# A change to a kernel

A Trainium2 kernel in raw Bass. Each change is traced through the code before it is run; then its result is given, and at the end why.

## The inputs

From the reference program:

~~~python
kernel_name = 'mk_cond_seq_d2_seqx_r2_6e005e'
~~~

The reference program's inputs, by name, type and shape:

~~~text
x: float32 [2, 2048, 512]
cond_1024: float32 [2, 512]
mask_BxSxSx11_ik0: int32 [2, 2048, 2048, 11]
L0_cond_Wq: float32 [512, 512]
L0_cond_bq: float32 [512]
L0_cond_Wk: float32 [512, 512]
L0_cond_bk: float32 [512]
L0_cond_Wv: float32 [512, 512]
L0_cond_bv: float32 [512]
L0_cond_Wo: float32 [512, 512]
L0_cond_bo: float32 [512]
L0_cond_Wln1: float32 [512, 1024]
L0_cond_bln1: float32 [1024]
L0_cond_Wln2: float32 [512, 1024]
L0_cond_bln2: float32 [1024]
L0_cond_W1: float32 [512, 2048]
L0_cond_b1: float32 [2048]
L0_cond_W2: float32 [2048, 512]
L0_cond_b2: float32 [512]
L1_cond_W_self: float32 [512, 1024]
L1_cond_b_self: float32 [512]
L1_cond_w_bias: float32 [11]
L1_cond_b_bias: float32 []
L1_cond_Wq: float32 [2, 512, 512]
L1_cond_bq: float32 [2, 512]
L1_cond_Wk: float32 [2, 512, 512]
L1_cond_bk: float32 [2, 512]
L1_cond_Wout: float32 [2, 16, 32, 512]
L1_cond_bout: float32 [2, 512]
~~~

## The kernel

This version passes the check below. Parts that the changes do not touch are left out, as marked.

~~~python
from contextlib import ExitStack
import numpy as np
import concourse.bass as bass
from concourse import mybir
F32 = mybir.dt.float32
F32R = mybir.dt.float32r
I32 = mybir.dt.int32
ALU = mybir.AluOpType
ACT = mybir.ActivationFunctionType
AX = mybir.AxisListType
B, S, D = 2, 2048, 512
H, HD = 16, 32
FF = 4 * D
NK = D // 128
NG, L = 20, 11
NEG = 9000000000000000.0
EPS = 1e-5
SCALE = 1.0 / float(np.sqrt(HD))
CH = 512
NCH = S // CH
VW = 560
TRI = ((0, 0), (0, 1), (1, 0))
HG = ((0, 6), (6, 5), (11, 5))
class Sig:
    def __init__(self, sem):
        self.sem, self.n = sem, 0
class Prog:
    def __init__(self, nc, ctx):
        self.nc, self.ctx = nc, ctx
        self.q = {"pe": nc.tensor, "act": nc.scalar, "dve": nc.vector, "pool": nc.gpsimd, "sp": nc.sync}
        self.seen = {}
        self.sigs = []
    def sig(self, name):
        self.sigs.append(Sig(self.ctx.enter_context(self.nc.semaphore(name))))
        return self.sigs[-1]
    def barrier(self):
        for eng in self.q:
            self.wait(eng, *[(s, s.n) for s in self.sigs])
    def wait(self, eng, *marks):
        for m in marks:
            if m is not None and self.seen.get((eng, m[0]), 0) < m[1]:
                self.seen[(eng, m[0])] = m[1]
                self.q[eng].wait_ge(m[0].sem, m[1])
    def op(self, eng, fn, sig=None, after=(), k=1):
        self.wait(eng, *after)
        ins = fn(self.q[eng])
        if sig is None:
            return None
        ins.then_inc(sig.sem, k)
        sig.n += k
        return (sig, sig.n)
    def dma(self, eng, dst, src, sig, after=()):
        return self.op(eng, lambda e: e.dma_start(dst, src), sig, after, 16)
def program(nc, a, stages="ABC"):
    qk_d = nc.dram_tensor("qk_d", [B, 4, D, S], F32, kind="Internal").ap()
    v_d = nc.dram_tensor("v_d", [B * S, D], F32, kind="Internal").ap()
    ao_d = nc.dram_tensor("ao_d", [B * S, D], F32, kind="Internal").ap()
    x2_d = nc.dram_tensor("x2_d", [B * S, D], F32, kind="Internal").ap()
    x3_d = nc.dram_tensor("x3_d", [B * S, D], F32, kind="Internal").ap()
    x_d = a["x"].rearrange("b s d -> (b s) d")
    out_d = a["out"].rearrange("b s d -> (b s) d")
    ctx = ExitStack()
    with ctx:
        p = Prog(nc, ctx)
        def sbt(cx, name, shape, dt=F32):
            return cx.enter_context(nc.sbuf_tensor(name, shape, dt))
        def place(name, shape, at, dt=F32):
            return nc.alloc_sbuf_tensor_at(name, shape, dt, offset=at)
        ps = ctx.enter_context(nc.psum_tensor("ps", [128, 8, 512], F32))
        ident = sbt(ctx, "ident", [128, 128])
        sc1 = sbt(ctx, "sc1", [128, 2, 2, NK, B])
        mhalf = sbt(ctx, "mhalf", [128, NK])
        bst = sbt(ctx, "bst", [128, NK, 6])
        mv = sbt(ctx, "mv", [128, 2, NK, 2])
        ve = sbt(ctx, "ve", [128, 2, NK])
        rstd = sbt(ctx, "rstd", [128, 2, NK])
        s_cd = p.sig("s_cd")
        ones_ready = p.op("pool", lambda e: e.memset(mhalf[:, :], -0.5), p.sig("s_mh"))
        s_ssp, s_ssv = p.sig("s_ssp"), p.sig("s_ssv")
        with ExitStack() as cx:
            wln = sbt(cx, "wln", [128, 2, NK, 2 * D])
            condT = sbt(cx, "condT", [128, NK, B])
            bln = sbt(cx, "bln", [128, 2, 8])
        s_wln = [p.sig(f"s_wln{i}") for i in range(2)]
        ss_ready = [None, None]
        def load_ss(i):
            nm = "12"[i]
            p.dma("sp", bln[:, i, :], a["bln" + nm + "c"], s_wln[i])
            if i == 0:
                p.dma("sp", condT[:, :, :], a["condT"].rearrange("(k p) b -> p k b", p=128), s_wln[i])
            p.dma("sp", wln[:, i, :, :], a["Wln" + nm].rearrange("(k p) n -> p k n", p=128), s_wln[i])
        def scale_shift(i):
            loaded = (s_wln[i], s_wln[i].n)
            for n in range(8):
                for k in range(NK):
                    m = p.op("pe", lambda e: e.matmul(
                        ps[:, 7, 32 * i + 2 * n:32 * i + 2 * n + 2], wln[:, i, k, 128 * n:128 * n + 128],
                        condT[:, k, :], start=(k == 0), stop=(k == NK - 1)),
                        s_ssp if k == NK - 1 else None, after=[loaded])
            for n in range(8):
                half, k = n // NK, n % NK
                ss_ready[i] = p.op("dve", lambda e: e.tensor_scalar(
                    sc1[:, i, half, k, :], ps[:, 7, 32 * i + 2 * n:32 * i + 2 * n + 2],
                    bln[:, i, n:n + 1], 1.0 - half, ALU.add, ALU.add), s_ssv, after=[m])
        load_ss(0)
        ident_ready = p.dma("sp", ident[:, :], a["c_ident"], s_cd)
        s_st, s_ag, s_ve, s_rs, s_xn = (p.sig(n) for n in ("s_st", "s_ag", "s_ve", "s_rs", "s_xn"))
        s_tp, s_hf, s_hh, s_hl = (p.sig(n) for n in ("s_tp", "s_hf", "s_hh", "s_hl"))
        class Front:
            def __init__(self, cx, tag, which, src):
                self.xin = sbt(cx, "xin" + tag, [128, NK, D])
                self.hf = sbt(cx, "hf" + tag, [128, 2, CH])
                self.hp = [sbt(cx, f"hp{tag}{i}", [128, 2, NK, CH], F32R) for i in range(2)]
                self.s_x = p.sig("s_xi" + tag)
                self.which, self.src = which, src
                self.read = None
                self.bank_free = [None, None]
                self.hf_free = [None, None]
                self.hp_free = [None, None]
                self.ready = {}
            def load(self, ci):
                self.x_ready = p.dma("sp", self.xin[:, :, :],
                                     self.src[CH * ci:CH * ci + CH, :].rearrange("(t p) d -> p t d", p=128),
                                     self.s_x, after=[self.read])
            def norm(self, ci):
                s = ci % 2
                for t in range(NK):
                    m = p.op("dve", lambda e, t=t: e.bn_stats(bst[:, t, :], self.xin[:, t, :]), s_st,
                             after=[self.x_ready])
                p.wait("dve", m)
                for t in range(NK):
                    m = p.op("dve", lambda e, t=t: e.bn_aggr(mv[:, s, t, :], bst[:, t, :]), s_ag)
                m = p.op("pool", lambda e: e.tensor_scalar(ve[:, s, :], mv[:, s, :, 1], EPS, None, ALU.add),
                         s_ve, after=[m])
                m = p.op("pool", lambda e: e.tensor_tensor(rstd[:, s, :], ve[:, s, :], mhalf[:, :], ALU.pow),
                         s_rs, after=[m, ones_ready])
                p.wait("dve", m)
                for t in range(NK):
                    self.x_normed = p.op("dve", lambda e, t=t: e.tensor_scalar(
                        self.xin[:, t, :], self.xin[:, t, :], mv[:, s, t, 0:1], rstd[:, s, t:t + 1],
                        ALU.subtract, ALU.mult), s_xn)
            def turn(self, ci, banks, ks=range(NK)):
                b = ci // NCH
                for k in ks:
                    bank = banks[k % 2]
                    for t in range(NK):
                        m = p.op("pe", lambda e, t=t, k=k, bank=bank: e.transpose(
                            ps[:, bank, 128 * t:128 * t + 128], self.xin[:, t, 128 * k:128 * k + 128], ident[:, :]),
                            s_tp if t == NK - 1 else None,
                            after=[self.x_normed, ident_ready, self.bank_free[k % 2]])
                    self.read = m
                    hf = self.hf[:, k % 2, :]
                    w = self.which
                    m = p.op("act", lambda e, k=k, bank=bank, hf=hf: e.activation(
                        hf, ps[:, bank, :], ACT.Identity, bias=sc1[:, w, 1, k, b:b + 1],
                        scale=sc1[:, w, 0, k, b:b + 1]), s_hf, after=[m, ss_ready[w], self.hf_free[k % 2]])
                    self.bank_free[k % 2] = m
                    hp = self.hp[ci % 2]
# ... lines 159 to 165 left out
        def split_weights(cx, tag, src, ktiles, n, tmp, free):
            parts = sbt(cx, "w" + tag, [128, 2, ktiles, n], F32R)
            v = src.rearrange("(k p) n -> p k n", p=128)
            for k in range(ktiles):
                j = k % len(free)
                t = tmp[:, j, 0:n]
                m = p.dma("sp", t, v[:, k, :], free[j][0], after=[free[j][1]])
                m2 = p.op("act", lambda e, k=k, t=t: e.activation(parts[:, 0, k, :], t, ACT.Copy), s_wh, after=[m])
                m = p.op("dve", lambda e, k=k, t=t: e.tensor_tensor(
                    parts[:, 1, k, :], t, parts[:, 0, k, :].bitcast(F32), ALU.subtract), s_wm, after=[m2])
                free[j][1] = m
            return parts, m
        cxA = ExitStack()
        NU = B * (H // 4) * NCH
        ksb = [sbt(cxA, "ks0", [128, 4, S], F32R), None]
        qsb = sbt(cxA, "qs", [128, 4, 4, CH], F32R)
        nmp = sbt(cxA, "nmp", [128, 16, 4])
        nm = sbt(cxA, "nm", [128, 16])
        nmr = sbt(cxA, "nmr", [16, 2, 128], F32R)
        s_ko = p.sig("s_ko")
        def pad_rows(t):
            for r0, r1, val in ((96, 128, 0.0),) + (((96, 98, 1.0),) if t is not qsb else ()):
                m = p.op("pool", lambda e: e.memset(t[r0:r1].bitcast(F32), val), s_ko)
                p.wait("pool", m)
            return m
        kones = [None, None]
        qzero = [None]
        s_kd = [p.sig(f"s_kd{i}") for i in range(2)]
        s_qd = [p.sig(f"s_qd{i}") for i in range(4)]
# ... lines 195 to 202 left out
        def load_k(w, stored, rs=(0, 1, 2)):
            b, f = w // 4, 128 * (w % 4)
            for r in rs:
                part = (2, 3, 2)[r]
                k_ready[w] = p.dma("sp", ksb[w % 2][32 * r:32 * r + 32, :, :].bitcast(F32),
                                   qk_d[b, part, f:f + 128, :].rearrange("(h e) s -> e h s", e=HD), s_kd[w % 2],
                                   after=[k_free[w % 2], kones[w % 2], *stored])
        def load_q(v, stored):
            w, qc = divmod(v, NCH)
            b, f = w // 4, 128 * (w % 4)
            for r, part in enumerate((0, 0, 1)):
                q_ready[v] = p.dma("sp", qsb[32 * r:32 * r + 32, v % 4, :, :].bitcast(F32),
                                   qk_d[b, part, f:f + 128, CH * qc:CH * qc + CH].rearrange("(h e) s -> e h s", e=HD),
                                   s_qd[v % 4], after=[q_free[v % 4], qzero[0], *stored])
        def max_bank():
            mb_ring.append(mb_ring.pop(0))
            return mb_ring[-1]
        def max_stream():
            for v in range(NU):
                w = v // NCH
                for n in range(64):
                    hq, kc = divmod(n, 4)
                    hh, qt = divmod(hq, 4)
                    i = max_bank()
                    m = p.op("pe", lambda e: e.matmul(
                        ps[:, i, :], qsb[0:96, v % 4, hh, 128 * qt:128 * qt + 128],
                        ksb[w % 2][0:96, hh, CH * kc:CH * kc + CH], start=True, stop=True), s_mm,
                        after=[q_ready[v], k_ready[w], mb_free[i]])
                    mb_free[i] = last = p.op("dve", lambda e: e.tensor_reduce(
                        nmp[:, hq, kc:kc + 1], ps[:, i, :], AX.X, ALU.max, negate=True), s_mr,
                        after=[m, nm_read[0]])
                    yield
                nm_read[0] = m = p.op("dve", lambda e: e.tensor_reduce(nm[:, :], nmp[:, :, :], AX.X, ALU.min), s_nm,
                                      after=[last])
                yield
                i = max_bank()
                m = p.op("pe", lambda e: e.transpose(ps[0:16, i, 0:128], nm[:, :], ident[:, :]), s_nt,
                         after=[m, mb_free[i]])
                m = p.op("dve", lambda e: e.tensor_copy(nmr[:, 0, :], ps[0:16, i, 0:128]), s_nh,
                         after=[m, nmr_free[0]])
                mb_free[i] = m = p.op("dve", lambda e: e.tensor_tensor(
                    nmr[:, 1, :], ps[0:16, i, 0:128], nmr[:, 0, :].bitcast(F32), ALU.subtract), s_nh, after=[m])
                for r in range(2):
                    nmr_free[0] = rows_ready[v] = p.dma(
                        "sp", qsb[96 + r:97 + r, v % 4, :, :].bitcast(F32), nmr[:, r, :].bitcast(F32), s_md,
                        after=[m, qzero[0]])
                yield
        maxima = max_stream()
        def pump(n):
            for _ in range(n):
                next(maxima, None)
        s_qo = [p.sig(f"s_qo{i}") for i in range(8)]
        s_qm, s_qh, s_ql, s_vm, s_ve2 = (p.sig(n) for n in ("s_qm", "s_qh", "s_ql", "s_vm", "s_ve2"))
        with ExitStack() as cx:
            bvB = sbt(cx, "bvB", [128, D])
            bqk = sbt(cx, "bqk", [128, 2, NK])
            fr = Front(cx, "a", 0, x_d)
            fr.load(0)
            tmp = sbt(cx, "wtmpa", [128, 4, D])
            free = [[p.sig(f"s_wt{j}"), None] for j in range(4)]
            fr.norm(0)
            wq, m_wq = split_weights(cx, "q", a["Wq"], NK, D, tmp, free)
            scale_shift(0)
            fr.turn(0, (0, 1))
            s_bd = p.sig("s_bd")
            p.dma("sp", bvB[:, :], a["bv"].rearrange("(a n) -> a n", a=1).broadcast_to([128, D]), s_bd)
            p.dma("sp", bqk[:, 0, :], a["bqc"], s_bd)
            biases = p.dma("sp", bqk[:, 1, :], a["bkc"], s_bd)
            wk, m_wk = split_weights(cx, "k", a["Wk"], NK, D, tmp, free)
            wv, m_wv = split_weights(cx, "v", a["Wv"], NK, D, tmp, free)
            load_ss(1)
            st = sbt(cx, "st", [128, 8, CH], F32R)
            vst = sbt(cx, "vst", [128, 4, D])
            s_vd = [p.sig(f"s_vd{i}") for i in range(4)]
            vst_free = [None] * 4
            bank_free = [None] * 8
            st_free = [None] * 8
            st_read = [None] * 8
            nst = 0
            nb = 0
            for ci in range(B * NCH):
                b, c = divmod(ci, NCH)
                if ci == 1:
                    scale_shift(1)
                    p.wait("pool", ss_ready[1], s_ssp and (s_ssp, s_ssp.n))
                    kones[0] = pad_rows(ksb[0])
                    qzero[0] = pad_rows(qsb)
                hp = fr.hp[ci % 2]
                if ci + 1 < B * NCH:
                    fr.load(ci + 1)
                    fr.norm(ci + 1)
                for j in range(2 * NK):
                    w, m_w, col = (wq, m_wq, j) if j < NK else (wk, m_wk, j - NK)
                    bank = 2 + nb % 4
                    nb += 1
                    if ci == NCH and j in (1, 3, 5):
                        load_k(0, stored0, (j // 2,))
                    if ci == NCH and j in (6, 7) or ci == NCH + 2 and j == 0:
                        load_q(j - 6 if j else 2, stored0)
                    if 3 <= j < 7 and ci + 1 < B * NCH:
                        fr.turn(ci + 1, (0, 1), (j - 3,))
                    for i, (x, y) in enumerate(TRI):
                        for k in range(NK):
                            if k == 1 and ci > NCH:
                                pump(1)
                            m = p.op("pe", lambda e, bank=bank, w=w, col=col, x=x, y=y, k=k, i=i, hp=hp: e.matmul(
                                ps[:, bank, :], w[:, x, k, 128 * col:128 * col + 128], hp[:, y, k, :],
                                start=(i == 0 and k == 0), stop=(i == 2 and k == NK - 1)),
                                s_qm if i == 2 and k == NK - 1 else None,
                                after=[m_w, fr.ready[ci], bank_free[bank]])
                    r0, r1 = nst % 8, (nst + 1) % 8
                    nst += 2
                    bias = bqk[:, j // NK, col:col + 1]
                    mh = p.op("act", lambda e, bank=bank, r0=r0, bias=bias: e.activation(
                        st[:, r0, :], ps[:, bank, :], ACT.Identity, bias=bias), s_qh,
                        after=[m, biases, st_free[r0], st_read[r0]])
                    ml = p.op("dve", lambda e, bank=bank, r0=r0, r1=r1, bias=bias: e.scalar_tensor_tensor(
                        out=st[:, r1, :], in0=ps[:, bank, :], scalar=bias, in1=st[:, r0, :].bitcast(F32),
                        op0=ALU.add, op1=ALU.subtract), s_ql, after=[m, mh, st_free[r1]])
                    bank_free[bank] = st_read[r0] = ml
                    for r, part, mm in ((r0, 0, mh), (r1, 1, ml)):
                        st_free[r] = p.dma("sp", qk_d[b, 2 * (j // NK) + part, 128 * col:128 * col + 128,
                                                     CH * c:CH * c + CH], st[:, r, :].bitcast(F32), s_qo[r], after=[mm])
                for t in range(NK):
                    bank = 2 + nb % 4
                    nb += 1
                    for i, (x, y) in enumerate(TRI):
                        for k in range(NK):
                            if k == 1 and ci > NCH:
                                pump(1)
                            m = p.op("pe", lambda e, bank=bank, t=t, x=x, y=y, k=k, i=i, hp=hp: e.matmul(
                                ps[:, bank, :], hp[:, x, k, 128 * t:128 * t + 128], wv[:, y, k, :],
                                start=(i == 0 and k == 0), stop=(i == 2 and k == NK - 1)),
                                s_vm if i == 2 and k == NK - 1 else None,
                                after=[m_wv, bank_free[bank]])
                    mv_ = bank_free[bank] = p.op("dve", lambda e, bank=bank, t=t: e.tensor_tensor(
                        vst[:, t, :], ps[:, bank, :], bvB[:, :], ALU.add), s_ve2, after=[m, biases, vst_free[t]])
                    rows0 = CH * ci + 128 * t
                    vst_free[t] = p.dma("sp", v_d[rows0:rows0 + 128, :], vst[:, t, :], s_vd[t], after=[mv_])
                fr.hp_free[ci % 2] = m
                if ci == NCH - 1:
                    stored0 = list(st_free)
        p.barrier()
        with ExitStack() as cx:
            ksb[1] = sbt(cx, "ks1", [128, 4, S], F32R)
            vq = sbt(cx, "vq", [128, 2, S // 128, 128])
            pt = sbt(cx, "pt", [128, 4, 2, 2 * CH])
# ... lines 350 to 358 left out
            (s_s, s_e, s_pv, s_po, s_pa, s_av, s_as, s_ab, s_sb, s_at, s_rc, s_an) = (
                p.sig(n) for n in ("s_s", "s_e", "s_pv", "s_po", "s_pa", "s_av", "s_as", "s_ab", "s_sb", "s_at",
                                   "s_rc", "s_an"))
            ones_r = p.op("pool", lambda e: e.memset(ones[:, :], 1.0), p.sig("s_on"))
            p.wait("pool", ones_r)
            kones[1] = pad_rows(ksb[1])
            vq_free, vq_ready = [None, None], {}
            def load_v(w):
                b, f = w // 4, 128 * (w % 4)
                vq_ready[w] = p.dma("sp", vq[:, w % 2, :, :],
                                    v_d[S * b:S * b + S, f:f + 128].rearrange("(t p) e -> p t e", p=128),
                                    s_vq[w % 2], after=[vq_free[w % 2]])
# ... lines 371 to 374 left out
            def scores(g, hh):
                v, kt = divmod(g, 16)
                w = v // NCH
                i = st_next[0] = (st_next[0] + 1) % 3
                m = p.op("pe", lambda e: e.matmul(
                    ps[:, i, :], ksb[w % 2][:, hh, 128 * kt:128 * kt + 128], qsb[:, v % 4, hh, :],
                    start=True, stop=True), s_s,
                    after=[q_ready[v], k_ready[w], rows_ready[v], kones[w % 2], st_free[i]])
                q_free[v % 4] = k_free[w % 2] = m
                c0 = CH * (hh % 2)
                st_free[i] = exp_done[g, hh] = p.op("act", lambda e: e.activation(
                    pt[:, g % 4, hh // 2, c0:c0 + CH], ps[:, i, :], ACT.Exp, scale=SCALE), s_e,
                    after=[m, *pt_free.get((g % 4, hh // 2), ())])
            av_free, as_free, pa_free = [None], [None], [None, None]
# ... lines 389 to 391 left out
            def values(g):
                v, kt = divmod(g, 16)
                w = v // NCH
                for hh in range(4):
                    m = p.op("pe", lambda e: e.matmul(
                        ps[32 * hh:32 * hh + 32, 4, :], vq[:, w % 2, kt, 32 * hh:32 * hh + 32],
                        pt[:, g % 4, hh // 2, CH * (hh % 2):CH * (hh % 2) + CH], start=(kt == 0), stop=(kt == 15)),
                        s_pv if hh == 3 else None, after=[exp_done[g, 3], vq_ready[w], av_free[0]])
                if kt == 15:
                    vq_free[w % 2] = m
# ... lines 402 to 405 left out
            KPB = (2, 3, 6, 9, 12)
            EXTRA = (0, 4, 8, 10)
            pb = {}
            def ones_rows(src, start, stop, *after):
                for r in range(4):
                    c0 = CH * (r // 2) + 256 * (r % 2)
                    m = p.op("pe", lambda e: e.matmul(
                        ps[32 * r:32 * r + 32, 5, 0:256], ones[:, :], src[:, c0:c0 + 256], start=start, stop=stop),
                        s_po if r == 3 else None, after=[ones_r, as_free[0], *after])
                return m
            def sums(g, used):
                v, kt = divmod(g, 16)
                pt_free[g % 4, 1] = (used,)
                if kt not in KPB:
                    m = ones_rows(pt[:, g % 4, 1, :], kt == 0, kt == 15)
                    pt_free[g % 4, 1] = (m,)
                if kt == 14:
                    pb["free"] = ones_rows(paccb[:, :], False, False, pb["sum"])
                if kt == 15:
                    as_free[0] = p.op("act", lambda e: e.activation(accs[:, v % 2, 0:256], ps[:, 5, 0:256], ACT.Copy),
                                      s_as, after=[m, accs_free[v % 2]])
                pt_free[g % 4, 0] = (used,)
                if kt == 0:
                    return
                a0 = pt[:, (g - 1) % 4, 0, :] if kt == 1 else pacc[:, v % 2, :]
                m = p.op("pool", lambda e: e.tensor_tensor(pacc[:, v % 2, :], a0, pt[:, g % 4, 0, :], ALU.add),
                         s_pa, after=[exp_done[g, 1], pa_free[v % 2], pacc_done.get(g - 1)])
                pacc_done[g] = m
                pt_free[g % 4, 0] = (used, m)
                if kt == 1:
                    pt_free[(g - 1) % 4, 0] = (*pt_free[(g - 1) % 4, 0], m)
                if kt in KPB[1:]:
                    b0 = pt[:, (g - 1) % 4, 1, :] if kt == KPB[1] else paccb[:, :]
                    pb["sum"] = m = p.op("pool", lambda e: e.tensor_tensor(
                        paccb[:, :], b0, pt[:, g % 4, 1, :], ALU.add), s_pa,
                        after=[exp_done[g, 3], pb.get("free"), pb.get("sum")])
                    pt_free[g % 4, 1] = (used, m)
                    if kt == KPB[1]:
                        pt_free[(g - 1) % 4, 1] = (*pt_free[(g - 1) % 4, 1], m)
            def sums_end(v):
                i = max_bank()
                for r in range(4):
                    c0 = CH * (r // 2) + 256 * (r % 2)
                    m = p.op("pe", lambda e: e.matmul(
                        ps[32 * r:32 * r + 32, i, 0:256], ones[:, :], pacc[:, v % 2, c0:c0 + 256],
                        start=True, stop=True), s_ab if r == 3 else None,
                        after=[pacc_done[16 * v + 15], mb_free[i]])
                pa_free[v % 2] = m
                mb_free[i] = p.op("act", lambda e: e.activation(
                    accs[:, v % 2, 256:512], ps[:, i, 0:256], ACT.Copy), s_sb, after=[m])
                return mb_free[i]
            def turn_sums(v, copied):
                i = max_bank()
                for t in range(4):
                    m = p.op("pe", lambda e: e.transpose(ps[:, i, 128 * t:128 * t + 128],
                                                         accs[:, v % 2, 128 * t:128 * t + 128], ident[:, :]),
                             s_at if t == 3 else None, after=[as_free[0], copied, mb_free[i]])
                accs_free[v % 2] = m
                mb_free[i] = p.op("dve", lambda e: e.reciprocal(
                    rs[:, :], ps[:, i, :].rearrange("p (g e) -> p g e", e=32)[:, :, 0]), s_rc,
                    after=[m, rs_read[0]])
                return mb_free[i]
            def turn_values(v, divisors):
                w, qc = divmod(v, NCH)
                i = max_bank()
                for t in range(4):
                    m = p.op("pe", lambda e: e.transpose(ps[:, i, 128 * t:128 * t + 128],
                                                         accv[:, v % 2, 128 * t:128 * t + 128], ident[:, :]),
                             s_at if t == 3 else None, after=[av_free[0], mb_free[i]])
                accv_free[v % 2] = m
                r5 = rs[:, :].rearrange("p (a s j x) -> p a s j x", a=2, s=2, j=2)
                vv = ps[:, i, :].rearrange("p (x s h e) -> p x s h e", x=2, s=2, e=HD)
                p.wait("dve", m, divisors, aop_free[w % 2])
                for pr in range(2):
                    for x in range(2):
                        dst = aop[:, w % 2, 4 * qc + 2 * x:4 * qc + 2 * x + 2, 64 * pr:64 * pr + 64]
                        m = p.op("dve", lambda e: e.tensor_tensor(
                            dst.rearrange("p s (j e) -> p s j e", e=HD), vv[:, x, :, 2 * pr:2 * pr + 2, :],
                            r5[:, 1 - pr, :, :, x].unsqueeze(3).to_broadcast([128, 2, 2, HD]), ALU.mult), s_an)
                mb_free[i] = rs_read[0] = m
                if qc == NCH - 1:
                    b, f = w // 4, 128 * (w % 4)
                    aop_free[w % 2] = p.dma(
                        "sp", ao_d[S * b:S * b + S, f:f + 128].rearrange("(t p) e -> p t e", p=128),
                        aop[:, w % 2, :, :], s_ao[w % 2], after=[m])
            mb_ring.append(3)
            load_v(0)
            while 0 not in rows_ready:
                pump(1)
            for hh in range(4):
                scores(0, hh)
            for g in range(16 * NU):
                v, kt = divmod(g, 16)
                if g % 64 == 0 and v + NCH < NU:
                    load_k(v // NCH + 1, [])
                    load_v(v // NCH + 1)
                if kt == 0 and v + 3 < NU:
                    load_q(v + 3, [])
                if g + 1 < 16 * NU:
                    while (g + 1) // 16 not in rows_ready:
                        pump(1)
                for hh in range(4):
                    if kt == 3 and hh == 1 and v:
                        divisors = turn_sums(v - 1, copied)
                    elif kt == 5 and hh == 1 and v:
                        turn_values(v - 1, divisors)
                    else:
                        pump(1)
                    if g + 1 < 16 * NU:
                        scores(g + 1, hh)
                used = values(g)
                if kt in EXTRA:
                    pump(1)
                sums(g, used)
                if kt == 1 and v:
                    copied = sums_end(v - 1)
            print('A2 top', nc.sbuf_base, nc.sbuf_top)
            turn_values(NU - 1, turn_sums(NU - 1, sums_end(NU - 1)))
        p.barrier()
        cxA.close()
        s_a3 = [p.sig(f"s_a3{i}") for i in range(4)]
        s_x3 = [p.sig(f"s_x3{i}") for i in range(4)]
        s_x2 = [p.sig(f"s_x2{i}") for i in range(4)]
        s_ot, s_oh, s_ol, s_om, s_ob, s_oo = (p.sig(n) for n in ("s_ot", "s_oh", "s_ol", "s_om", "s_ob", "s_oo"))
        cxB = ExitStack()
        NF = FF // 128
        at1 = (nc.sbuf_base + 31) // 32 * 32
        at2 = at1 + 65536
        w1 = sbt(cxB, "w1", [128, 4, 2, NK, 512], F32R)
        w2 = sbt(cxB, "w2", [128, 4, 2, 4, D], F32R)
        with ExitStack() as cx:
            wtb = sbt(cx, "wtb", [128, 4, D])
            s_wv = [p.sig(f"s_wv{j}") for j in range(4)]
            wt_free = [None] * 4
            v1 = a["W1"].rearrange("(k p) n -> p k n", p=128)
            v2 = a["W2"].rearrange("(k p) n -> p k n", p=128)
            ff_loaded = {}
            def load_ff(n):
                if n < 16:
                    k, c0 = divmod(n, 4)
                    src = v1[:, k, 512 * c0:512 * c0 + 512]
                else:
                    src = v2[:, n - 16, :]
                ff_loaded[n] = p.dma("sp", wtb[:, n % 4, :], src, s_wv[n % 4], after=[wt_free[n % 4]])
            def split_ff(n):
                if n < 16:
                    k, c0 = divmod(n, 4)
                    dh, dl = (w1[:, c0, x, k, :] for x in range(2))
                else:
                    dh, dl = (w2[:, n // 4 - 4, x, n % 4, :] for x in range(2))
                t, j = wtb[:, n % 4, :], n % 4
                mh = p.op("act", lambda e: e.activation(dh, t, ACT.Copy), s_wh, after=[ff_loaded[n]])
                wt_free[j] = p.op("dve", lambda e: e.tensor_tensor(dl, t, dh.bitcast(F32), ALU.subtract), s_wm,
                                  after=[mh])
                return wt_free[j]
            boB = sbt(cx, "boB", [128, D])
            tmp = sbt(cx, "wtmpo", [128, 4, D])
            s_bo = p.sig("s_bo")
            bo_ready = p.dma("sp", boB[:, :], a["bo"].rearrange("(a n) -> a n", a=1).broadcast_to([128, D]), s_bo)
            free = [[p.sig(f"s_wu{j}"), None] for j in range(4)]
            wo, m_wo = split_weights(cx, "o", a["Wo"], NK, D, tmp, free)
            ao = sbt(cx, "ao", [128, 4, D])
# ... lines 568 to 570 left out
            NT = B * S // 128
# ... lines 572 to 574 left out
            def a3_load(t):
                j = t % 4
                ar[t] = p.dma("sp", ao[:, j, :], ao_d[128 * t:128 * t + 128, :], s_a3[j], after=[ao_free[j]])
                xrr[t] = p.dma("sp", xr[:, j, :], x_d[128 * t:128 * t + 128, :], s_x3[j], after=[xr_free[j]])
            def a3_turn(t):
                j, r = t % 4, t % 3
                for k in range(NK):
                    m = p.op("pe", lambda e, k=k: e.transpose(
                        ps[:, r, 128 * k:128 * k + 128], ao[:, j, 128 * k:128 * k + 128], ident[:, :]),
                        s_ot if k == 3 else None, after=[ar[t], tb_free[r]])
                ao_free[j] = m
                mh = p.op("act", lambda e: e.activation(aT[:, r, 0, :], ps[:, r, :], ACT.Copy), s_oh,
                          after=[m, aT_free[r]])
                tr[t] = tb_free[r] = p.op("dve", lambda e: e.tensor_tensor(
                    aT[:, r, 1, :], ps[:, r, :], aT[:, r, 0, :].bitcast(F32), ALU.subtract), s_ol,
                    after=[mh])
                xr_b = p.op("pool", lambda e: e.tensor_tensor(x2[:, j, :], xr[:, j, :], boB[:, :], ALU.add),
                            s_ob, after=[xrr[t], bo_ready, x2_free[j]])
                xr_free[j] = xrr[t] = xr_b
# ... lines 594 to 597 left out
            for t in range(NT):
# ... lines 599 to 605 left out
                for i, (x, y) in enumerate(TRI):
                    for k in range(NK):
                        m = p.op("pe", lambda e, x=x, y=y, k=k, i=i, r=r: e.matmul(
                            ps[:, 4 + r, :], aT[:, r, x, 128 * k:128 * k + 128], wo[:, y, k, :],
                            start=(i == 0 and k == 0), stop=(i == 2 and k == NK - 1)),
                            s_om if i == 2 and k == NK - 1 else None, after=[tr[t], m_wo, ob_free[r]])
                aT_free[r] = m
                ob_free[r] = m = p.op("dve", lambda e, j=j, r=r: e.tensor_tensor(
                    x2[:, j, :], ps[:, 4 + r, :], x2[:, j, :], ALU.add), s_oo, after=[m, xrr[t]])
                x2_free[j] = p.dma("sp", x2_d[128 * t:128 * t + 128, :], x2[:, j, :], s_x2[j], after=[m])
        p.wait("sp", *x2_free)
        p.barrier()
        s_f1, s_g, s_gh, s_gl, s_f2, s_rb, s_ro = (p.sig(n) for n in (
            "s_f1", "s_g", "s_gh", "s_gl", "s_f2", "s_rb", "s_ro"))
        s_rd = [p.sig(f"s_rd{i}") for i in range(4)]
        s_rs3 = [p.sig(f"s_rs{i}") for i in range(4)]
        s_c = {n: p.sig("s_c" + n) for n in ("pe", "act", "dve", "pool")}
        def pe(fn, *after):
            return p.op("pe", fn, s_c["pe"], after)
        def dve(fn, *after):
            return p.op("dve", fn, s_c["dve"], after)
        def act(fn, *after):
            return p.op("act", fn, s_c["act"], after)
        def pool(fn, *after):
            return p.op("pool", fn, s_c["pool"], after)
        def home(name, at):
            return place(name, [128, NK, 512], at)[:, :, :]
# ... lines 633 to 642 left out
        def c_weights(group, after):
            def kt(v):
                return v.rearrange("(k p) n -> p k n", p=128)
            if group == 0:
                todo = (("wcT", wcT, kt(a["WsT"][D:2 * D, :])), ("wvT", wvT, kt(a["WsT"][0:D, :])))
            elif group < 3:
                d = group - 1
                todo = ((("wkT", d), wkT[d], kt(a["gWkT"][d])), (("wqn", d), wqn[d], kt(a["gWq"][d])))
            else:
                todo = (("wnat", wnat, kt(a["Ws"][:, 0:D])), (("woT", 0), woT0, kt(a["gWoT"][0])))
            for i, (name, dst, src) in enumerate(todo):
                cw[name] = p.dma("sp", dst, src, s_cw[2 * group + i], after=after)
        with ExitStack() as cx:
            fr = Front(cx, "b", 1, x2_d)
            fr.load(0)
            b1c = sbt(cx, "b1c", [128, NF])
            b2B = sbt(cx, "b2B", [128, D])
            s_b1 = p.sig("s_b1")
            p.dma("sp", b1c[:, :], a["b1c"], s_b1)
            b12 = p.dma("sp", b2B[:, :], a["b2"].rearrange("(a n) -> a n", a=1).broadcast_to([128, D]), s_b1)
            fr.norm(0)
            fr.turn(0, (6, 7))
            g32 = sbt(cx, "g32", [128, 3, CH])
            gp = sbt(cx, "gp", [128, 2, 2, CH], F32R)
# ... lines 667 to 671 left out
            def ff1(q):
                ci, f = divmod(q, NF)
                hp = fr.hp[ci % 2]
                r = q % 2
                for i, (x, y) in enumerate(TRI):
                    for k in range(NK):
                        m = p.op("pe", lambda e, x=x, y=y, k=k, i=i: e.matmul(
                            ps[:, 4 + r, :], w1[:, f // 4, x, k, 128 * (f % 4):128 * (f % 4) + 128], hp[:, y, k, :],
                            start=(i == 0 and k == 0), stop=(i == 2 and k == NK - 1)),
                            s_f1 if i == 2 and k == NK - 1 else None,
                            after=[fr.ready[ci], ff_split, f1_free[r]])
                if f == NF - 1:
                    fr.hp_free[ci % 2] = m
                s3 = q % 3
                f1_free[r] = m = p.op("act", lambda e: e.activation(
# ... lines 687 to 692 left out
            def ff2(q):
                ci, f = divmod(q, NF)
                r = q % 2
                for t in range(4):
                    for i, (x, y) in enumerate(TRI):
                        m = p.op("pe", lambda e, x=x, y=y, t=t, i=i: e.matmul(
                            ps[:, t, :], gp[:, r, x, 128 * t:128 * t + 128], w2[:, f // 4, y, f % 4, :],
                            start=(i == 0 and f == 0), stop=(i == 2 and f == NF - 1)),
                            s_f2 if i == 2 else None, after=[gr[q], acc_free[t]])
                    if f == NF - 1:
                        rows0 = CH * ci + 128 * t
                        acc_free[t] = mo = p.op("dve", lambda e, t=t: e.tensor_tensor(
                            res[:, t, :], ps[:, t, :], res[:, t, :], ALU.add), s_ro, after=[m, res_ready[t]])
                        res_free[t] = p.dma("sp", x3_d[rows0:rows0 + 128, :], res[:, t, :], s_rs3[t], after=[mo])
                        if rows0 % S == 0:
                            x40_stored.append(res_free[t])
                gp_free[r] = m
            NQ = B * NCH * NF
            ff1(0)
            for q in range(NQ):
                ci, f = divmod(q, NF)
                if f == 1:
                    res_ready = []
                    for t in range(4):
                        rows0 = CH * ci + 128 * t
                        m = p.dma("sp", res[:, t, :], x2_d[rows0:rows0 + 128, :], s_rd[t], after=[res_free[t]])
                        res_ready.append(p.op("pool", lambda e, t=t: e.tensor_tensor(
                            res[:, t, :], res[:, t, :], b2B[:, :], ALU.add), s_rb, after=[m, b12]))
                if f == 2 and ci + 1 < B * NCH:
                    fr.load(ci + 1)
                if f == 5 and ci + 1 < B * NCH:
                    fr.norm(ci + 1)
                if 8 <= f < 12 and ci + 1 < B * NCH:
                    fr.turn(ci + 1, (6, 7), (f - 8,))
                if q + 1 < NQ:
                    ff1(q + 1)
                    w1_read = (s_f1, s_f1.n)
                ff2(q)
                if ci == B * NCH - 1:
                    if f in (3, 7, 11):
                        c_weights(f // 4, [w1_read])
                    if f == 4:
                        c_weights(3, [(s_f2, s_f2.n)])
                if q == NQ - 1:
                    for b in range(B):
                        cw["x40"] = p.dma("sp", x40[NG * b:NG * b + NG, :], x3_d[S * b:S * b + NG, :], s_cw[8],
                                          after=x40_stored)
        p.wait("sp", *res_free)
        p.barrier()
        with ExitStack() as cx:
# ... lines 743 to 751 left out
            onb = sbt(cx, "onb", [3, 4])
            condT = sbt(cx, "condT2", [128, NK, B])
            s_cl = p.sig("s_cl")
            for dst, src in ((condT[:, :, :], a["condT"].rearrange("(k p) b -> p k b", p=128)),
                             (colb[:, 0, :], a["bsc"]), (colb[:, 1, :], a["gbqc"][0]), (colb[:, 2, :], a["gbqc"][1]),
                             (colb[:, 3, :], a["gbkc"][0]), (colb[:, 4, :], a["gbkc"][1]),
# ... lines 758 to 767 left out
            NB = B * NG
# ... lines 769 to 777 left out
            gm_ = {(d, b): place(f"gm{d}{b}", [128, NK, 320],
                                 at2 + 57344 if d * b else at1 + 49152 + 5120 * (d + 2 * b))[:, :, :]
                   for d in range(2) for b in range(B)}
            lc = sbt(cx, "lc", [128, B, NK, 4])
            lq = sbt(cx, "lq", [128, B, NK, 4])
            lb = sbt(cx, "lb", [128, 2, NK, 4])
            rt = sbt(cx, "rt", [4, 2, 2, D])
            m = dve(lambda e: e.tensor_reduce(nz40[:, 0:1], x40[0:NB, :], AX.X, ALU.add), cw["x40"])
            nzr = dve(lambda e: e.tensor_scalar(nz40[:, 1:2], nz40[:, 0:1], 0.0, None, ALU.not_equal), m)
            for k in range(NK):
# ... lines 788 to 791 left out
            for n in range(NK):
                for k in range(NK):
                    m = pe(lambda e: e.matmul(ps[:, 0, 2 * n:2 * n + 2], wcT[:, k, 128 * n:128 * n + 128],
                                              condT[:, k, :], start=(k == 0), stop=(k == 3)), cw["wcT"], small)
            qt_r = dve(lambda e: e.tensor_copy(qtT[:, :, :], ps[:, 0, 0:8].rearrange("p (n b) -> p n b", b=2)), m)
            m = pe(lambda e: e.matmul(ps[:, 2, 0:NB], nz40[:, 1:2].to_broadcast([NB, 128]), ident[0:NB, 0:NB],
                                      start=True, stop=True), nzr)
            nb_r = dve(lambda e: e.tensor_copy(nzb[:, :], ps[:, 2, 0:NB]), m)
            for n in range(NK):
                for k in range(NK):
                    kv_m = pe(lambda e: e.matmul(ps[:, 3, NB * n:NB * n + NB], wvT[:, k, 128 * n:128 * n + 128],
                                                 xT40[:, k, :], start=(k == 0), stop=(k == 3)), x_r, cw["wvT"])
            z = [pool(lambda e: e.memset(t, 0.0)) for t in (lc[:, :, :, 2:4], lq[:, :, :, :], lb[:, :, :, 0:2])][-1]
            lc_r = pool(lambda e: e.tensor_copy(lc[:, :, :, 0:2], condT[:, :, :].rearrange("p k b -> p b k").unsqueeze(3)
                                                .to_broadcast([128, B, NK, 2])), small)
# ... lines 807 to 813 left out
            rows_r, rt_free, row_bank = {}, [None, None], [None, None]
            def split_rows(n, b, bank, c0, w, m):
                r, src, dst = n % 2, ps[0:4, bank, 0:w], rows[:, b, c0:c0 + w]
                hi, lo = rt[:, r, 0, 0:w], rt[:, r, 1, 0:w]
                m = act(lambda e: e.activation(hi.bitcast(F32R), src, ACT.Copy), m, rt_free[r])
                row_bank[n % 2] = m = dve(lambda e: e.tensor_tensor(lo, src, hi, ALU.subtract), m)
                m = dve(lambda e: e.tensor_scalar(lo, lo, sel[:, 1:2], None, ALU.mult), m)
                rt_free[r] = rows_r[b, c0] = dve(lambda e: e.scalar_tensor_tensor(
                    out=dst, in0=hi, scalar=sel[:, 0:1], in1=lo, op0=ALU.mult, op1=ALU.add), m)
# ... lines 823 to 910 left out
            NT = B * S // 128
            at = [at1]
            def take(name, *shape, dt=F32):
                t = place(name, [128, *shape], at[0], dt)
                at[0] += 4 * int(np.prod(shape))
                return t[(slice(None),) * (1 + len(shape))]
            NX = 5
# ... lines 918 to 935 left out
            M = {}
            def mk(name, t):
                return M.get((name, t))
            def c_load(t):
                M["x", t] = p.dma("sp", xt[:, t % NX, :], x3_d[128 * t:128 * t + 128, :], s_xt[t % NX],
                                  after=[mk("out", t - NX)])
                M["adj", t] = p.dma("sp", ad[:, t % 3, :], a["adj"][128 * t:128 * t + 128, :], s_ad[t % 3],
                                    after=[mk("ad_read", t - 3)])
            def c_zero(t):
                j = t % 2
                m = act(lambda e: e.activation(junk, xt[:, t % NX, :], ACT.Copy, accum_out=tsum[:, j:j + 1]),
                        M["x", t], mk("zsum", t - 1), mk("nz", t - 2))
                M["zsum", t] = m
                M["nz", t] = dve(lambda e: e.tensor_scalar(nzt[:, j, 0:2], tsum[:, j:j + 1].to_broadcast([128, 2]), 0.0,
                                                           None, ALU.not_equal), m, nz1, mk("nzt_read", t - 2))
# ... lines 951 to 963 left out
            def c_edges(t):
                av = ad[:, t % 3, :].rearrange("p (m l) -> p m l", l=L)
                awv = aw.rearrange("p (m l) -> p m l", l=L)
                m = dve(lambda e: e.tensor_reduce(cnt[:, :], av, AX.X, ALU.add), M["adj", t], mk("ms", t - 1))
                m2 = M["ad_read", t] = dve(lambda e: e.tensor_tensor(
                    awv, av, wbB[:, 0:11].unsqueeze(1).to_broadcast([128, 40, L]), ALU.mult), mk("vb", t - 1))
                m = M["ms", t] = dve(lambda e: e.tensor_scalar(ms[:, :], cnt[:, :], 0.0, -NEG, ALU.is_le, ALU.mult), m,
                                     mk("c2", t - 1))
                m2 = M["vb", t] = dve(lambda e: e.tensor_reduce(vb[:, :], awv, AX.X, ALU.add), m2, mk("c2", t - 1))
                M["c2", t] = dve(lambda e: e.scalar_tensor_tensor(
                    out=c2[:, t % 2, :], in0=vb[:, :], scalar=wbB[:, 11:12], in1=ms[:, :], op0=ALU.add, op1=ALU.add),
                    m, m2, mk("af", t - 2))
# ... lines 976 to 988 left out
            def c_self(t):
                b, j = t // (NT // B), t % 2
                for i, (x, y) in enumerate(TRI):
                    for k in range(NK):
                        p.op("pe", lambda e: e.matmul(
                            ps[:, 3 + j, :], xp[:, j, x, 128 * k:128 * k + 128], wvp[:, y, k, :],
                            start=(i == 0 and k == 0), stop=False, skip_group_check=True),
                            after=[mk("out", t - 2)])
                M["self", t] = pe(lambda e: e.matmul(ps[:, 3 + j, :], nzT[:, j, :], rows[:, b, 0:D],
                                                     start=False, stop=False, skip_group_check=True))
# ... lines 999 to 1011 left out
            def c_exp(t):
                j = t % 2
                M["exp", t] = act(lambda e: e.activation(ex[:, j, :], af[:, j, :], ACT.Exp), M["sub", t],
                                  mk("turn_w", t - 2))
            def c_soft2(t):
                j = t % 2
                e3 = ex[:, j, :].rearrange("p (g m) -> p g m", m=NG)
                m = dve(lambda e: e.tensor_reduce(sm[:, j, :], e3, AX.X, ALU.add), M["exp", t])
                m = dve(lambda e: e.reciprocal(rc[:, j, :], sm[:, j, :]), m, mk("w", t - 2))
                M["w", t] = pool(lambda e: e.tensor_tensor(
                    e3, e3, rc[:, j, :].unsqueeze(2).to_broadcast([128, 32, NG]), ALU.mult), m)
# ... lines 1023 to 1037 left out
            def c_heads(t):
                b, j = t // (NT // B), t % 2
                for d in range(2):
                    for q, (h0, nh) in enumerate(HG):
                        M["heads", t] = pe(lambda e: e.matmul(
                            ps[:, 3 + j, 32 * h0:32 * (h0 + nh)], wT[0:20 * nh, j, 3 * d + q, :],
                            vw[0:20 * nh, b, d, q, 0:32 * nh], start=False, stop=(d == 1 and q == 2),
                            skip_group_check=True), M[("wTa", "wTb")[d], t])
            def c_out(t):
                o = ot[:, t % 3, :]
                M["out", t] = dve(lambda e: e.scalar_tensor_tensor(
                    out=o, in0=ps[:, 3 + t % 2, :], scalar=0.0, in1=xt[:, t % NX, :], op0=ALU.max, op1=ALU.add),
                    M["heads", t], mk("stored", t - 3))
                M["stored", t] = p.dma("sp", out_d[128 * t:128 * t + 128, :], o, s_oo[t % 3], after=[M["out", t]])
# ... lines 1052 to 1057 left out
            for t in range(-1, NT):
# ... lines 1059 to 1075 left out
                if t >= 0:
                    c_heads(t)
                    c_out(t)
            p.wait("sp", *[M["stored", t] for t in range(NT - 3, NT)])
        cxB.close()
def lay_out(i):
# ... lines 1082 to 1091 left out
    def col(v):
        return c(v.reshape(-1, 128).T)
    return {
# ... lines 1095 to 1108 left out
        "c_on": np.tile(np.array([0, 0, 1, 1], np.float32), (3, 1)),
    }
def kernel(**inputs):
    import concourse.bacc as bacc
    from concourse.bass_utils import run_bass_kernel_spmd
    arrays = lay_out(inputs)
    nc = bacc.Bacc("TRN2", target_bir_lowering=False, num_devices=1)
    aps = {n: nc.dram_tensor("in_" + n, v.shape, mybir.dt.from_np(v.dtype), kind="ExternalInput").ap()
           for n, v in arrays.items()}
    aps["out"] = nc.dram_tensor("out_0", (B, S, D), F32, kind="ExternalOutput").ap()
    program(nc, aps)
    r = run_bass_kernel_spmd(nc, [{"in_" + n: v for n, v in arrays.items()}], core_ids=[0])
    return r.results[0]["out_0"]
~~~

## The check

Each version is built for the chip and then run in the instruction-level simulator with its race detector on. The run must end, and the outputs must be finite and agree with the reference within bounds. A version can fail by a data race, a semaphore race, a deadlock, NaN or inf, wrong values, a read of memory that it has not written, or a refusal by the build. The simulator fills memory that was never written with NaN and refuses most reads of bytes that still belong to an earlier tile.

## Change 1, to the kernel above

~~~diff
--- before.py
+++ after.py
@@ -81,27 +81,32 @@
             wln = sbt(cx, "wln", [128, 2, NK, 2 * D])
             condT = sbt(cx, "condT", [128, NK, B])
             bln = sbt(cx, "bln", [128, 2, 8])
-        s_wln = [p.sig(f"s_wln{i}") for i in range(2)]
+        s_wln = [p.sig(f"s_wln{i}") for i in range(4)]
+        s_sml = [p.sig(f"s_sml{i}") for i in range(2)]
+        wln_ready, sml = [[], []], [None, None]
         ss_ready = [None, None]
         def load_ss(i):
             nm = "12"[i]
-            p.dma("sp", bln[:, i, :], a["bln" + nm + "c"], s_wln[i])
+            sml[i] = p.dma("sp", bln[:, i, :], a["bln" + nm + "c"], s_sml[i])
             if i == 0:
-                p.dma("sp", condT[:, :, :], a["condT"].rearrange("(k p) b -> p k b", p=128), s_wln[i])
-            p.dma("sp", wln[:, i, :, :], a["Wln" + nm].rearrange("(k p) n -> p k n", p=128), s_wln[i])
+                sml[0] = p.dma("sp", condT[:, :, :], a["condT"].rearrange("(k p) b -> p k b", p=128), s_sml[0])
+            for n in range(4 if i == 0 else 1):
+                c0, c1 = (256 * n, 256 * n + 256) if i == 0 else (0, 2 * D)
+                wln_ready[i].append(p.dma(
+                    "sp", wln[:, i, :, c0:c1], a["Wln" + nm][:, c0:c1].rearrange("(k p) n -> p k n", p=128),
+                    s_wln[i + n]))
         def scale_shift(i):
-            loaded = (s_wln[i], s_wln[i].n)
             for n in range(8):
                 for k in range(NK):
                     m = p.op("pe", lambda e: e.matmul(
                         ps[:, 7, 32 * i + 2 * n:32 * i + 2 * n + 2], wln[:, i, k, 128 * n:128 * n + 128],
                         condT[:, k, :], start=(k == 0), stop=(k == NK - 1)),
-                        s_ssp if k == NK - 1 else None, after=[loaded])
+                        s_ssp if k == NK - 1 else None, after=[sml[i], wln_ready[i][n // 2 if i == 0 else 0]])
             for n in range(8):
                 half, k = n // NK, n % NK
                 ss_ready[i] = p.op("dve", lambda e: e.tensor_scalar(
                     sc1[:, i, half, k, :], ps[:, 7, 32 * i + 2 * n:32 * i + 2 * n + 2],
-                    bln[:, i, n:n + 1], 1.0 - half, ALU.add, ALU.add), s_ssv, after=[m])
+                    bln[:, i, n:n + 1], 1.0 - half, ALU.add, ALU.add), s_ssv, after=[m, sml[i]])
         load_ss(0)
         ident_ready = p.dma("sp", ident[:, :], a["c_ident"], s_cd)
         s_st, s_ag, s_ve, s_rs, s_xn = (p.sig(n) for n in ("s_st", "s_ag", "s_ve", "s_rs", "s_xn"))
@@ -270,7 +275,6 @@
             biases = p.dma("sp", bqk[:, 1, :], a["bkc"], s_bd)
             wk, m_wk = split_weights(cx, "k", a["Wk"], NK, D, tmp, free)
             wv, m_wv = split_weights(cx, "v", a["Wv"], NK, D, tmp, free)
-            load_ss(1)
             st = sbt(cx, "st", [128, 8, CH], F32R)
             vst = sbt(cx, "vst", [128, 4, D])
             s_vd = [p.sig(f"s_vd{i}") for i in range(4)]
@@ -284,14 +288,19 @@
                 b, c = divmod(ci, NCH)
                 if ci == 1:
                     scale_shift(1)
-                    p.wait("pool", ss_ready[1], s_ssp and (s_ssp, s_ssp.n))
-                    kones[0] = pad_rows(ksb[0])
-                    qzero[0] = pad_rows(qsb)
                 hp = fr.hp[ci % 2]
-                if ci + 1 < B * NCH:
-                    fr.load(ci + 1)
-                    fr.norm(ci + 1)
+                if ci == 0:
+                    fr.load(1)
+                    load_ss(1)
                 for j in range(2 * NK):
+                    if j == 1 and ci + 1 < B * NCH:
+                        fr.norm(ci + 1)
+                    if ci == 1 and j == 2:
+                        p.wait("pool", ss_ready[1], (s_ssp, s_ssp.n), (s_rs, s_rs.n))
+                        kones[0] = pad_rows(ksb[0])
+                        qzero[0] = pad_rows(qsb)
+                    if j == 7 and ci + 2 < B * NCH:
+                        fr.load(ci + 2)
                     w, m_w, col = (wq, m_wq, j) if j < NK else (wk, m_wk, j - NK)
                     bank = 2 + nb % 4
                     nb += 1
@@ -519,7 +528,6 @@
                 sums(g, used)
                 if kt == 1 and v:
                     copied = sums_end(v - 1)
-            print('A2 top', nc.sbuf_base, nc.sbuf_top)
             turn_values(NU - 1, turn_sums(NU - 1, sums_end(NU - 1)))
         p.barrier()
         cxA.close()
~~~

### Trace

1. Hunks in order.
 - Hunk 1: `s_wln` grows from two semaphores to four and `s_sml` (two) is new. `bln` and `condT` count on `s_sml[i]`. `wln[:, 0]` arrives in four 256-column DMAs on `s_wln[0..3]`, `wln[:, 1]` in one on `s_wln[1]`. The matmuls and the DVE adds get new waits.
 - Hunk 2: `load_ss(1)` leaves the weight section.
 - Hunk 3: `load_ss(1)` follows `fr.load(1)` at `ci == 0`; `fr.norm(ci + 1)` moves to `j == 1`; the pads of `ksb[0]` and `qsb` move to `ci == 1, j == 2`; `fr.load(ci + 2)` runs at `j == 7`.
 - Hunk 4: a `print` goes.

2. Column coverage for i = 0. The pieces are 0-256, 256-512, 512-768 and 768-1024. Matmul n reads columns 128n to 128n+128 and waits on piece `n // 2`: n=0 piece 0, n=3 (384-512) piece 1, n=7 (896-1024) piece 3. For i = 1 the single DMA covers `(0, 2 * D)` and every n takes index 0. Each matmul waits for the bytes it reads.

3. Small operands. `s_sml[0]` gets 16 for `bln` and 16 for `condT`, and `sml[0]` is the second mark, 32. Could 32 be reached with either transfer incomplete? No: 32 is the full sum of both, and the Trainium skill's DMA page says the full increment means all data landed. `sml[1]` is 16, for `bln[:, 1]` alone. `scale_shift(1)` also reads `condT`; PE already waited for 32 in `scale_shift(0)`. DVE reads `bln` with `after=[m, sml[i]]`, which names its own DMA.

4. `s_wln[1]` is shared: piece 1 of i = 0 takes it to 16, and the DMA for i = 1 takes it to 32. Can the later DMA's increments satisfy PE's wait for 16? That requires both in flight together. SP queue order alone would not prevent it, since DMAs do not complete in issue order. The SP queue first reaches `fr.load(1)`, whose `after=[self.read]` is the fourth `s_tp` mark of `fr.turn(0, (0, 1))`. SP has not waited on `s_tp` before, so `wait_ge(s_tp, 4)` is emitted. Those transposes sit behind `scale_shift(0)` on PE, which has already passed `s_wln[1] >= 16`. `load_ss(1)` is issued only after that SP wait, so the first DMA has landed and its wait has been met. `scale_shift(1)` then waits for 32; `seen` holds 16, so the wait is emitted.

5. Reused bytes. The `with ExitStack()` around `wln`, `condT` and `bln` closes at once, so later tiles take that space. `wln` is 2·4·1024·4 = 32768 bytes per partition, and `ksb[0]` is 4·2048·4 = 32768. With stack allocation `ksb[0]` lies over `wln`, and the start of `qsb` over `condT` (32 bytes) and `bln` (64). Does a pad or load write there while the old contents are needed? The last readers are PE and DVE in `scale_shift(1)`. The pads follow `p.wait("pool", ss_ready[1], (s_ssp, s_ssp.n), (s_rs, s_rs.n))`: the final DVE mark and the final PE mark. `load_k(0)` and `load_q` wait on `kones[0]` and `qzero[0]`. The first is issued at `ci == 4, j == 1`, long after the pads at `ci == 1, j == 2`, so neither is still None. `load_ss(1)` writes at `ci == 0`, before the pads, and its landing is required by `scale_shift(1)`.

6. The added `s_rs` wait is Pool waiting on Pool. At that point `s_rs.n` counts norms 0, 1 and 2, all earlier in Pool's queue, norm(2) having been issued at `j == 1`. It is met without later Pool work.

7. The `xin` rotation, which is a single buffer.
 - `ci = 0`: load(1) before the loop, norm(1) at j=1, turn(1) at j=3..6, load(2) at j=7.
 - `ci = 1`: norm(2) at j=1 waits on load(2)'s mark, turn(2) at j=3..6, load(3) at j=7.
 - `ci = 5`: load(7) at j=7. `ci = 6`: norm(7), turn(7), no load as 8 < 8 fails. `ci = 7`: nothing.
 
 Can load(2) overwrite rows still to be transposed? At j=7, `self.read` is the mark of k=3 from j=6, the last reader of chunk 1. The Trainium skill's TensorE page says matmuls complete in program order, so the earlier transposes are done as well. DVE's in-place writes precede them by `x_normed`. `s_x` is safe too: DVE's wait for the previous load precedes those transposes, so two loads never overlap on it.

8. `norm` state. `bst`, `mv`, `ve` and `rstd` keep their parity slots, and consecutive norms keep their order on DVE and Pool. The Pool operations for norm(2) still follow the `s_ag` mark, and DVE still waits on `s_rs` before reading `rstd`. `norm(ci + 1)` comes before the first `turn(ci + 1)` at j=3. Part of `turn` is left out, but its calls keep their position relative to the matmuls and `fr.hp_free`.

9. PSUM bank 7. `scale_shift(1)` writes columns 32-47 after DVE read columns 0-15 in `scale_shift(0)`. A collision goes by bank, so is there an order? ACT's affine in turn(0) waits `ss_ready[0]`, and each such result frees a transpose bank: turn(0)'s k=2 transposes wait on `self.bank_free`. PE therefore knows the DVE reads ended before `ci == 1`. The new reads wait on the last matmul's mark.

10. Deadlock. Each wait names a mark from an instruction already emitted in Python order: load(ci+2) names j=6's transposes, norm names a load from an earlier point, and the pads name `scale_shift(1)`. SP's wait at j=7 holds back later stores, but PE's j=6 transposes need only earlier stores. No cycle can form.

11. Resources. Four semaphores are added; the printed ones come to roughly 110 with more hidden, against the 256 on the core, of which some are reserved. SBUF sizes do not change. Each split DMA has 1 KiB runs over 128 partitions and four k blocks, far under the descriptor limit. The barrier loops over `p.sigs` and includes the new ones.

12. Nothing found stays open. The riskiest new access is the second use of `s_wln[1]`; it is closed by `after=[self.read]` in `fr.load(1)`, placed immediately before `load_ss(1)`. Next is the overlay of `wln` by the pads, closed by the Pool wait. The forecast is a pass.

Verdict before the run: it passes the check (chance of passing: 90 in 100).

### Result

The version passed the check.

## Why change 1 passed

A near version failed with a data race:

~~~text
RaceCondition: Serialization hazard (Pool instruction with Q7 core 6 writing SBUF partitions 96-111 then Pool instruction with Q7 core 0 writing SBUF partitions 96-111): the earlier instruction is Pool instruction #12 and engine Pool is only synchronized with Pool instructions through #11 when the current instruction issues; two Q7 cores both reading, or both writing, the same 16 SBUF partitions at the same time can corrupt data and hang the Pool engine (seen on trn2 hardware). Make the Pool engine wait for the earlier instruction's completion before it issues the current one.
Earlier instruction:
[cut]
~~~

From that version to this one:

~~~diff
--- before.py
+++ after.py
@@ -297,5 +297,5 @@
                         fr.norm(ci + 1)
                     if ci == 1 and j == 2:
-                        p.wait("pool", ss_ready[1], (s_ssp, s_ssp.n))
+                        p.wait("pool", ss_ready[1], (s_ssp, s_ssp.n), (s_rs, s_rs.n))
                         kones[0] = pad_rows(ksb[0])
                         qzero[0] = pad_rows(qsb)
~~~

The most exposed place is the moved pad. `pad_rows` starts at partition 96 (`t[r0:r1]`, 96 to 128), so its core 0 writes partitions 96-111. The `pow` into `rstd[:, s, :]` starts at partition 0, so there core 6 writes 96-111. The message supplies the deciding rule: two Q7 cores must not both write the same 16 partitions at once. The Trainium skill's GPSIMD page adds that consecutive Pool instructions are no barrier between cores.

In the passing kernel, `scale_shift(1)` and the pads preceded `fr.norm(2)`. The latest Pool work was norm(1)'s `pow`. DVE had waited for it through `p.wait("dve", m)` before the adds of `scale_shift(1)`, so `ss_ready[1]` covered it. The change issues `fr.norm(2)` at `j == 1`, after `scale_shift(1)` and before the pads at `j == 2`, so `ss_ready[1]` says nothing about its `pow`.

The near version lacked only `(s_rs, s_rs.n)`. Its Pool instruction #12 is likely norm(2)'s `pow`, and #11 the `ve` add it waits for; the cut message names neither. With the added wait, `s_rs >= 3` is met before the first pad. Inside `pad_rows`, `p.wait("pool", m)` keeps later Pool work behind each memset.

On a chip. No chip run of this version is shown, and a pass in the simulator leaves that open.

The trace in hindsight. The forecast was right, but the main risk was not weighed. Step 6 came closest: it found that `s_rs.n` counts norms 0, 1 and 2, which recounts to 3, yet asked only whether the wait can be met and not what it orders. No step compared the Q7 core maps of the pad and the `pow`, and step 12 ranked `s_wln[1]` and the `wln` overlay as the riskiest places. One detail of step 8 is false: `bst` has no parity slot, since `bst[:, t, :]` is indexed by `t` alone and every norm rewrites it. That does no harm here, because DVE's wait on `s_rs` in each norm comes after the last `bn_aggr` that reads it.

The pass agrees with steps 4, 5 and 7 on the shared semaphore, the overlay and the `xin` rotation in the simulator. Step 8 rested partly on the left-out lines of `turn`, and step 11 on a rough semaphore total.

To carry over. When a change moves Pool work between a wait and a Pool write that starts at another partition, map both instructions' Q7 cores from their start partitions and check that the wait covers the newest earlier Pool instruction.
